# A change to a kernel

A Trainium2 kernel in Tile for eight cores. Each change is traced through the code before it is run; then its result is given, and at the end why.

## The inputs

From the reference program:

~~~python
kernel_name = 'mk_cond_seq_d1_seqx_r2_440f1b'
~~~

The reference program's inputs, by name, type and shape, before any split over the cores:

~~~text
x: bfloat16 [8, 512, 576]
cond_1152: bfloat16 [8, 576]
L0_cond_qkv_w: bfloat16 [576, 1728]
L0_cond_qkv_b: bfloat16 [1728]
L0_cond_out_w: bfloat16 [576, 576]
L0_cond_out_b: bfloat16 [576]
L0_cond_w1: bfloat16 [576, 2304]
L0_cond_b1: bfloat16 [2304]
L0_cond_w2: bfloat16 [2304, 576]
L0_cond_b2: bfloat16 [576]
L0_cond_ada_w: bfloat16 [576, 3456]
L0_cond_ada_b: bfloat16 [3456]
~~~

## The kernel

This version passes the check below.

~~~python
import contextlib
from concourse import bass, mybir
from concourse.masks import make_identity
from concourse.libnrt import PhysicalAddress
from concourse.replica_groups import get_dma_mask_from_physical, logical_to_physical_core_id
BF = mybir.dt.bfloat16
F32 = mybir.dt.float32
I32 = mybir.dt.int32
AX = mybir.AxisListType.X
ACT = mybir.ActivationFunctionType
ALU = mybir.AluOpType
B, T, D, H, HD, E = 8, 512, 576, 16, 36, 4
F = E * D
EPS = 1e-6
KC = [(112 * i, 112) for i in range(4)] + [(448, 128)]
NT = T // 128
NM = F // 128
LIMIT = 70.0 * 6.0
def input_shard_spec():
    ax = ("core_a", "core_b", "hbm")
    return {"x": (ax, None, None), "cond_1152": (ax, None)}
def kernel(tc, ins, outs):
    nc = tc.nc
    x, c = ins["x"], ins["cond_1152"]
    qkv_w, qkv_b = ins["L0_cond_qkv_w"], ins["L0_cond_qkv_b"]
    out_w, out_b = ins["L0_cond_out_w"], ins["L0_cond_out_b"]
    w1, b1 = ins["L0_cond_w1"], ins["L0_cond_b1"]
    w2, b2 = ins["L0_cond_w2"], ins["L0_cond_b2"]
    ada_w, ada_b = ins["L0_cond_ada_w"], ins["L0_cond_ada_b"]
    out = outs[0]
    def row_ap(src, offset, dims):
        a = src[:].copy()
        return bass.AP(tensor=a.tensor, offset=a.offset + offset, ap=[list(d) for d in dims])
    with (
        tc.sbuf_pool(name="w", bufs=1) as wp,
        tc.sbuf_pool(name="act", bufs=1) as ap_,
        tc.sbuf_pool(name="p", bufs=5) as pp,
        tc.sbuf_pool(name="tmp", bufs=2) as tp,
        tc.tile_pool(name="dram", bufs=1, space=bass.MemoryType.DRAM) as dp,
        contextlib.ExitStack() as banks,
    ):
        def psum(ns, np_):
            banks.close()
            return (
                banks.enter_context(tc.psum_pool(name="ps_s", bufs=ns, reuse_waits="tile")),
                banks.enter_context(tc.psum_pool(name="ps_p", bufs=np_, reuse_waits="tile")),
            )
        pss, psp = psum(2, 4)
        identf = wp.tile([128, 128], F32, name="identf")
        make_identity(nc, identf[:])
        nc.scalar.preload_act_table_set("natural_log_exp_and_others")
        zero = wp.tile([128, T], BF, name="zero")
        nc.vector.memset(zero[:], 0.0)
        vec1 = wp.tile([32, 128], BF, name="vec1")
        vec2 = wp.tile([64, 128], BF, name="vec2")
        nc.vector.memset(vec1[:], 0.0)
        nc.vector.memset(vec2[:], 0.0)
        xt = wp.tile([128, NT, D], BF, name="xt")
        ada01 = wp.tile([128, 5, 2 * D], BF, name="ada01", tag="ada01")
        ada25 = wp.tile([128, 5, 4 * D], BF, name="ada25", tag="big")
        wqkv = wp.tile([128, 5, 3 * D], BF, name="wqkv", tag="wqkv")
        wo = wp.tile([128, 5, D], BF, name="wo")
        w1s = wp.tile([128, 5, F], BF, name="w1s")
        w2s = wp.tile([128, NM, D], BF, name="w2s")
        b2r = wp.tile([128, D], BF, name="b2r")
        bg = wp.tile([128, 4, 144], BF, name="bg")
        def load_kc(dst, src, c0, c1, eng, d0=None):
            e0 = c0 if d0 is None else d0
            e1 = e0 + c1 - c0
            eng.dma_start(out=dst[:112, 0:4, e0:e1], in_=src[0:448, c0:c1].rearrange("(k p) c -> p k c", p=112))
            eng.dma_start(out=dst[:, 4, e0:e1], in_=src[448:576, c0:c1])
        xv = x[0].rearrange("(p t) d -> p t d", t=NT)
        nc.sync.dma_start(out=xt[:, 0:2, :], in_=xv[:, 0:2, :])
        nc.sync.dma_start(out=xt[:, 2:4, :], in_=xv[:, 2:4, :])
        nc.scalar.dma_start(out=vec1[10:15, :], in_=row_ap(c, 0, [(112, 5), (1, 128)]))
        nc.sync.dma_start(out=vec1[0:10, :], in_=row_ap(ada_b, 0, [(D, 2), (112, 5), (1, 128)]))
        load_kc(ada01, ada_w, 0, 2 * D, nc.sync)
        for n in range(2):
            nc.gpsimd.dma_start(
                out=vec2[33 + 4 * n : 37 + 4 * n, :].rearrange("j (g d) -> j g d", g=4),
                in_=row_ap(qkv_b, n * D, [(144, 4), (36, 4), (1, 32)]),
            )
        qb = wp.tile([33, 2 * D], BF, name="qb")
        nc.gpsimd.dma_start(out=qb[32:33, :], in_=row_ap(qkv_b, 0, [(2 * D, 1), (1, 2 * D)]))
        nc.gpsimd.dma_start(out=vec2[0:18, :], in_=row_ap(b1, 0, [(128, NM), (1, 128)]))
        nc.gpsimd.dma_start(out=vec2[18:23, :], in_=row_ap(qkv_b, 2 * D, [(112, 5), (1, 128)]))
        for c0, c1 in ((0, 288), (D, D + 288), (288, D), (D + 288, 2 * D), (2 * D, 3 * D)):
            load_kc(wqkv, qkv_w, c0, c1, nc.sync)
        load_kc(ada25, ada_w, 2 * D, 6 * D, nc.sync, 0)
        for g in range(4):
            nc.sync.dma_start(out=bg[32 * g : 32 * g + 32], in_=row_ap(ada_b, 2 * D + 144 * g, [(0, 32), (D, 4), (1, 144)]))
        load_kc(wo, out_w, 0, D, nc.sync)
        nc.sync.dma_start(out=wo[112:113, 0, :], in_=row_ap(out_b, 0, [(D, 1), (1, D)]))
        nc.sync.dma_start(out=b2r[:], in_=row_ap(b2, 0, [(0, 128), (1, D)]))
        w2v = w2[:, :].rearrange("(k p) c -> p k c", p=128)
        def load_w2(a, b):
            nc.sync.dma_start(out=w2s[:, a:b, :], in_=w2v[:, a:b, :])
        load_w2(0, NM)
        nc.sync.dma_start(out=w1s[:, 0:4, :], in_=w1[0:512, :].rearrange("(k p) c -> p k c", p=128))
        for n in range(2):
            nc.sync.dma_start(out=w1s[64 * n : 64 * n + 64, 4, 0 : F // 2], in_=w1[512:576, n * F // 2 : (n + 1) * F // 2])
        ident = wp.tile([128, 128], BF, name="ident")
        gm = wp.tile([128, 4], F32, name="gm")
        jm = wp.tile([128, 4], F32, name="jm")
        sm = wp.tile([128, 4], F32, name="sm")
        qm = wp.tile([128, 1], F32, name="qm")
        perm = wp.tile([128, 128], BF, name="perm")
        ones = wp.tile([128, 1], F32, name="ones")
        nhalf = wp.tile([128, 1], F32, name="nhalf")
        epsb = wp.tile([128, 1], F32, name="epsb")
        vT1 = wp.tile([128, 32], F32, name="vT1")
        vT2 = wp.tile([128, 64], F32, name="vT2")
        yT = ap_.tile([128, 5, T], BF, name="yT", tag="yT")
        qT = ap_.tile([128, 5, T], BF, name="qT", tag="qT")
        kT = ap_.tile([128, 8, T], BF, name="kT", tag="kT")
        V = ap_.tile([128, NT, H, HD + 1], BF, name="V", tag="V")
        qam = wp.tile([128, 5], F32, name="qam")
        kam = wp.tile([128, 5], F32, name="kam")
        wx = wp.tile([128, 5, 128], BF, name="wx")
        xb = ap_.tile([128, NT, D], F32, name="xb")
        scb = wp.tile([128, 5, 32], BF, name="scb")
        b2m = wp.tile([128, D], F32, name="b2m")
        attn = ap_.tile([128, NT, H, HD], BF, name="attn")
        atn = attn[:].rearrange("p t h d -> p t (h d)")
        x2 = ap_.tile([128, NT, D], F32, name="x2")
        aT = ap_.tile([128, 5, T], BF, name="aT")
        y2T = ap_.tile([128, 5, T], BF, name="y2T", tag="yT")
        ET = mybir.EngineType
        order = lambda: tc.manual_schedule(engines={ET.PE, ET.Activation, ET.DVE, ET.Pool})
        def mods_rows(ms, dt, eng):
            ps = psp.tile([128, 2, 144], F32, name="mrow_ps", tag="p")
            for kk, (k0, kn) in enumerate(KC):
                for g in range(4):
                    mov = ada25[:kn, kk, :].rearrange("p (m c) -> p m c", m=4)[:, ms, 144 * g : 144 * g + 144]
                    nc.tensor.matmul(ps[32 * g : 32 * g + 32], scb[:kn, kk, :], mov, start=kk == 0, stop=kk == 4)
            r = wp.tile([128, 2, 144], dt, name=f"mrow{dt}")
            nc.vector.tensor_add(r[:], ps[:], bg[:, ms, :])
            d = dp.tile([2, 4, 144], dt, name=f"mrow_d{dt}")
            eng.dma_start(out=d[:].rearrange("n g c -> g n c"), in_=r[:].rearrange("(g r) n c -> g r n c", g=4)[:, 0])
            return d
        def ln_stats(src, name):
            st = tp.tile([128, 2, 6], F32, name=name + "_st")
            for hf in range(2):
                nc.vector.bn_stats(st[:, hf, :], src[:, hf * 288 : hf * 288 + 288])
            mv = tp.tile([128, 2], F32, name=name + "_mv")
            nc.vector.bn_aggr(mv[:], st[:])
            return mv
        def ln_norm(src, t, mv, rs, name):
            xn = ap_.tile([128, D], BF, name=f"{name}_xn{t}", tag=f"xn{t}")
            nc.vector.tensor_scalar(xn[:], src, mv[:, 0:1], rs[:], ALU.subtract, ALU.mult)
            return xn
        def affine(eng, dst, src, mul, add):
            if eng == 0:
                nc.vector.tensor_scalar(dst, src, mul, add, ALU.mult, ALU.add)
            else:
                nc.scalar.activation(dst, src, ACT.Identity, bias=add, scale=mul)
        with order():
            nc.gpsimd.memset(ones[:], 1.0)
            nc.gpsimd.memset(nhalf[:], -0.5)
            nc.gpsimd.memset(epsb[:], EPS)
            for n in range(2):
                nc.gpsimd.tensor_copy(
                    vec2[32:33, :].rearrange("p (g n j d) -> p n g j d", g=4, n=2, j=4)[:, n],
                    qb[32:33, n * D : n * D + D].rearrange("p (j g d) -> p g j d", j=4, g=4)[:, :, :, 32:36],
                )
            nc.vector.tensor_copy(ident[:], identf[:])
            nc.vector.reduce_sum(gm[:], identf[:].rearrange("p (g r) -> p g r", g=4), axis=AX)
            for j in range(4):
                nc.vector.reduce_sum(jm[:, j : j + 1], identf[:].rearrange("p (g r) -> p g r", g=4)[:, :, 4 * j : 4 * j + 4], axis=mybir.AxisListType.XY)
            nc.vector.reduce_sum(sm[:], identf[:].rearrange("p (g r) -> p r g", g=4)[:, 16:20, :], axis=AX)
            nc.vector.reduce_sum(qm[:], jm[:], axis=AX)
            mvs, rss, xns = [], [], []
            ypair = [[None, None], [None, None]]
            qps = pss.tile([128, 2, T], F32, name="qps", tag="s")
            kps = pss.tile([128, 2, T], F32, name="kps", tag="s")
            qps = [qps[:, j, :] for j in range(2)]
            kps = [kps[:, j, :] for j in range(2)]
            def warm(n):
                for _ in range(n):
                    nc.tensor.matmul(qps[0], zero[:, 0:128], zero[:], start=True, stop=True)
            def ln1_rs(t):
                lv = tp.tile([128, 1], F32, name=f"lv{t}")
                nc.scalar.activation(lv[:], mvs[t][:, 1:2], ACT.Ln, bias=epsb[:])
                rs = tp.tile([128, 1], F32, name=f"rs{t}")
                nc.scalar.activation(rs[:], lv[:], ACT.Exp, scale=-0.5)
                rss.append(rs)
            def ln1_T(t, xn):
                if t % 2 == 0:
                    ypair[t // 2] = [psp.tile([128, 4, 256], BF, name=f"yps{t}{j}", tag="p") for j in range(2)]
                for kk, (k0, kn) in enumerate(KC):
                    nc.tensor.transpose(ypair[t // 2][kk % 2][:kn, kk // 2, t % 2 * 128 : t % 2 * 128 + 128], xn[:, k0 : k0 + kn], ident[:])
            m01_ps = [kps[1][:, 0:10]] * 2
            m01 = wp.tile([128, 10], F32, name="m01")
            def m01_mm(a, b):
                for ci in range(a, b):
                    c0 = KC[ci][0]
                    for kk, (k0, kn) in enumerate(KC):
                        for n in range(2):
                            nc.tensor.matmul(
                                m01_ps[ci][:, 2 * ci + n : 2 * ci + n + 1], ada01[:kn, kk, n * D + c0 : n * D + c0 + 128], sc[:kn, kk : kk + 1],
                                start=ci in (0, 2) and kk == 0 and n == 0, stop=kk == 4, skip_group_check=True,
                            )
            def m01_add(a, b):
                cs = slice(2 * a, 2 * b)
                bias = vT1[:, 0:10].rearrange("p (n c) -> p c n", n=2)[:, a:b, :]
                nc.vector.tensor_add(m01[:, cs].rearrange("p (c n) -> p c n", n=2), m01_ps[a][:, cs].rearrange("p (c n) -> p c n", n=2), bias)
            def y_evac(half, kks):
                for kk in kks:
                    kn = KC[kk][1]
                    affine(kk % 2, yT[:kn, kk, half * 256 : half * 256 + 256], ypair[half][kk % 2][:kn, kk // 2, :], m01[:kn, 2 * kk + 1 : 2 * kk + 2], m01[:kn, 2 * kk : 2 * kk + 1])
            warm(6)
            v_ps = psp.tile([128, 32], BF, name="v_ps", tag="p")
            nc.tensor.transpose(v_ps[:], vec1[:], ident[:32, :32])
            warm(5)
            mvs.append(ln_stats(xt[:, 0, :], "ln10"))
            nc.vector.tensor_copy(vT1[:], v_ps[:])
            nc.vector.tensor_scalar_add(vT1[:, 5:10], vT1[:, 5:10], 1.0)
            cT = vT1[:, 10:15]
            sig = wp.tile([128, 5], F32, name="sig")
            nc.scalar.activation(sig[:], cT, ACT.Exp, scale=-1.0)
            ln1_rs(0)
            mvs.append(ln_stats(xt[:, 1, :], "ln11"))
            ln1_rs(1)
            nc.vector.tensor_scalar_add(sig[:], sig[:], 1.0)
            nc.vector.reciprocal(sig[:], sig[:])
            xns.append(ln_norm(xt[:, 0, :], 0, mvs[0], rss[0], "ln1"))
            ln1_T(0, xns[0])
            sc = wp.tile([128, 5], BF, name="sc")
            nc.vector.tensor_mul(sc[:], sig[:], cT)
            xns.append(ln_norm(xt[:, 1, :], 1, mvs[1], rss[1], "ln1"))
            ln1_T(1, xns[1])
            warm(1)
            mvs.append(ln_stats(xt[:, 2, :], "ln12"))
            ln1_rs(2)
            mvs.append(ln_stats(xt[:, 3, :], "ln13"))
            ln1_rs(3)
            m01_mm(0, 2)
            m01_add(0, 2)
            y_evac(0, (0, 1))
            m01_ps += [psp.tile([128, 10], F32, name="m01b_ps", tag="p")] * 3
            m01_mm(2, 5)
            m01_add(2, 5)
            y_evac(0, (2, 3, 4))
            xns.append(ln_norm(xt[:, 2, :], 2, mvs[2], rss[2], "ln1"))
            xns.append(ln_norm(xt[:, 3, :], 3, mvs[3], rss[3], "ln1"))
            def heads_mm(ps, col, kk, cols, a=0):
                kn = KC[kk][1]
                for g in range(4):
                    c0 = col + HD * g
                    nc.tensor.matmul(ps[32 * g : 32 * g + 32, cols], wqkv[:kn, kk, c0 : c0 + 32], yT[:kn, kk, a + cols.start : a + cols.stop], start=kk == 0, stop=kk == 4)
            def qk_half(half, cols, pss_):
                for kk in range(5):
                    for col, ps in zip(cols, pss_):
                        heads_mm(ps, col, kk, slice(half * 256, half * 256 + 256))
            qk_half(0, (0, 144), qps)
            ln1_T(2, xns[2])
            ln1_T(3, xns[3])
            y_evac(1, range(5))
            qk_half(0, (D, D + 144), kps)
            v2_ps = psp.tile([128, 64], BF, name="v2_ps", tag="p")
            nc.tensor.transpose(v2_ps[:], vec2[:], ident[:64, :64])
            nc.vector.tensor_copy(vT2[:], v2_ps[:])
            qk_half(1, (0, 144), qps)
            qk_half(1, (D, D + 144), kps)
            nc.gpsimd.memset(perm[:], 0.0)
            pv4 = perm[:].rearrange("p (g r) -> p g r", g=4)
            nc.gpsimd.tensor_copy(pv4[:, :, 0:16], identf[:].rearrange("p (g r) -> p g r", g=4)[:, :, 16:32])
            for n in range(2):
                for kk, (k0, kn) in enumerate(KC):
                    nc.gpsimd.tensor_copy(
                        wx[:kn, kk, :].rearrange("p (g n j d) -> p n g j d", g=4, n=2, j=4)[:, n],
                        wqkv[:kn, kk, n * D : n * D + D].rearrange("p (j g d) -> p g j d", j=4, g=4)[:, :, :, 32:36],
                    )
            nc.gpsimd.memset(V[:, :, :, HD : HD + 1], 1.0)
            nc.gpsimd.tensor_copy(scb[:], sc[:].unsqueeze(2).broadcast_to([128, 5, 32]))
            nc.gpsimd.memset(aT[96:128, 0, :], 1.0)
            def proj(lhs_of):
                ps = psp.tile([128, T], F32, name="proj", tag="p")
                for kk, (k0, kn) in enumerate(KC):
                    nc.tensor.matmul(ps[:], lhs_of(kk, kn), yT[:kn, kk, :], start=kk == 0, stop=kk == 4)
                return ps
            def absmax(dst, src):
                nc.vector.tensor_reduce(dst, src, AX, ALU.max, apply_absolute_value=True)
            def qk_tile(k, j, ps, eng, a=0, b=T):
                dst, bias = (kT if k else qT)[:, j, :], vT2[:, 33 + 4 * k + j : 34 + 4 * k + j]
                if eng:
                    nc.scalar.activation(dst[:, a:b], ps, ACT.Identity, bias=bias)
                else:
                    nc.vector.tensor_scalar_add(dst[:, a:b], ps, bias)
                if b == T and not (k and j == 3):
                    absmax((kam if k else qam)[:, j : j + 1], dst)
            def qk_piece(k, j, a=0, b=T):
                ps = psp.tile([128, b - a], F32, name="hproj", tag="p")
                for kk in range(5):
                    heads_mm(ps, k * D + 144 * j, kk, slice(0, b - a), a)
                qk_tile(k, j, ps[:], 0, a, b)
            exm = wp.tile([128, 1], BF, name="exm")
            qk = wp.tile([128, 5], F32, name="qk")
            ex = wp.tile([128, T], BF, name="ex")
            kx = wp.tile([128, T], BF, name="kx")
            def extras():
                ps = proj(lambda kk, kn: wx[:kn, kk, :])
                nc.scalar.activation(ex[:], ps[:], ACT.Identity, bias=vT2[:, 32:33])
                absmax(exm[:], ex[:])
            def extras_k():
                ps = psp.tile([128, T], F32, name="kxps", tag="p")
                nc.tensor.matmul(ps[:], perm[:], ex[:], start=True, stop=True)
                nc.scalar.copy(kx[:], ps[:])
            def extras_max():
                ps = psp.tile([128, 1], F32, name="kxm", tag="p")
                nc.tensor.matmul(ps[:], perm[:], exm[:], start=True, stop=True)
                nc.vector.scalar_tensor_tensor(qk[:, 4:5], exm[:], qm[:], ps[:], ALU.mult, ALU.mult)
            def v_mm(t, h0, h1, a=0, b=5, ps=None):
                if ps is None:
                    ps = psp.tile([128, HD * (h1 - h0)], F32, name="vps", tag="p")
                for kk in range(a, b):
                    kn = KC[kk][1]
                    nc.tensor.matmul(ps[:, :], yT[:kn, kk, t * 128 : t * 128 + 128], wqkv[:kn, kk, 2 * D + HD * h0 : 2 * D + HD * h1], start=kk == 0, stop=kk == 4, skip_group_check=True)
                return ps
            def v_evac(t, h0, h1, ps, eng=0):
                dst, src = V[:, t, h0:h1, 0:HD], ps[:, :].rearrange("p (h d) -> p h d", d=HD)
                if eng:
                    nc.scalar.copy(dst, src)
                else:
                    nc.vector.tensor_copy(dst, src)
            def v_tile(t, h0, h1, eng=0):
                v_evac(t, h0, h1, v_mm(t, h0, h1), eng)
            def kx_tile(j):
                nc.vector.tensor_scalar(kT[:, 4 + j, :], kx[:], jm[:, j : j + 1], sm[:, j : j + 1], ALU.mult, ALU.add)
            qk_tile(0, 0, qps[0], 1)
            qk_tile(0, 1, qps[1], 1)
            qk_tile(1, 0, kps[0], 1)
            qk_tile(1, 1, kps[1], 1)
            extras()
            v_tile(0, 0, 8, 1)
            extras_k()
            nc.vector.tensor_scalar_mul(qT[:, 4, :], ex[:], qm[:])
            ps = v_mm(1, 0, 8, 0, 3)
            extras_max()
            v_mm(1, 0, 8, 3, 5, ps)
            v_evac(1, 0, 8, ps, 1)
            def bound_in(j0, j1):
                n = j1 - j0
                qkx = wp.tile([128, n], F32, name=f"qkx{j0}")
                if j1 == 4:
                    absmax(kam[:, 3:4], kT[:, 3, :])
                nc.vector.tensor_mul(qk[:, j0:j1], qam[:, j0:j1], kam[:, j0:j1])
                nc.vector.scalar_tensor_tensor(qkx[:], jm[:, j0:j1], qk[:, 4:5], qk[:, j0:j1], ALU.mult, ALU.add)
                qkm = wp.tile([128, 4, n], F32, name=f"qkm{j0}")
                nc.vector.tensor_mul(
                    qkm[:], qkx[:].unsqueeze(1).broadcast_to([128, 4, n]), gm[:].unsqueeze(2).broadcast_to([128, 4, n])
                )
                return qkm
            def bound_out(j0, j1, qkm, bound_ps):
                nc.tensor.matmul(bound_ps, ones[:], qkm[:].rearrange("p g j -> p (g j)"), start=True, stop=True, skip_group_check=True)
                bound = wp.tile([1, 1], F32, name=f"bound{j0}")
                nc.vector.reduce_max(bound[:], bound_ps, axis=AX)
                safe = wp.tile([1, 1], I32, name=f"safe{j0}")
                nc.vector.tensor_scalar(safe[:], bound[:], LIMIT, None, ALU.is_le)
                return safe
            def load_safe(safe):
                return nc.values_load(
                    safe[:], engines=[ET.PE, ET.DVE], min_val=0, max_val=1,
                    skip_runtime_bounds_check_because="a comparison gives 0 or 1",
                )
            def guard(j0, j1, safe_r, ps):
                with tc.If(safe_r < 1):
                    mx = tp.tile([128, 128], F32, name="mx")
                    nc.vector.memset(mx[:], 0.0)
                    for qt in range(NT):
                        sl = slice(qt * 128, qt * 128 + 128)
                        for j in range(j0, j1):
                            for g in range(4):
                                gs = slice(32 * g, 32 * g + 32)
                                nc.tensor.matmul(ps[:], qT[gs, j, sl], kT[gs, j, :], start=True, stop=False)
                                nc.tensor.matmul(ps[:], qT[gs, 4, sl], kT[gs, 4 + j, :], start=False, stop=True)
                                col = 32 * g + 16 + j
                                nc.vector.tensor_reduce(mx[:, col : col + 1], ps[:], AX, ALU.max, negate=True)
                        nc.tensor.transpose(ps[:, 0:128], mx[:], identf[:])
                        nc.vector.tensor_add(qT[:, 4, sl], qT[:, 4, sl], ps[:, 0:128])
            qkm = bound_in(0, 2)
            kx_tile(0)
            v_tile(2, 0, 8, 1)
            gps = psp.tile([128, T], F32, name="gps", tag="p")
            safe = bound_out(0, 2, qkm, gps[0:1, 0:8])
            v_tile(3, 0, 8, 1)
            ps = v_mm(0, 8, 12)
            guard(0, 2, load_safe(safe), gps)
            v_evac(0, 8, 12, ps)
        m2 = wp.tile([128, D], BF, name="m2")
        m5 = wp.tile([128, D], BF, name="m5")
        def scores(j, half, kp):
            P = pp.tile([128, 4, 2, 256], BF, name="P")
            ss = [pss.tile([128, 2, 2, 256], F32, name="s") for _ in range(2)]
            qs = slice(half * 256, half * 256 + 256)
            for kj, qj in ((j, j), (4 + j, 4)):
                for k2 in range(2):
                    ks = slice((2 * kp + k2) * 128, (2 * kp + k2) * 128 + 128)
                    for g in range(4):
                        gs = slice(32 * g, 32 * g + 32)
                        nc.tensor.matmul(
                            ss[g // 2][:, g % 2, k2, :], kT[gs, kj, ks], qT[gs, qj, qs],
                            start=qj == j and k2 == 0, stop=qj == 4, skip_group_check=True,
                        )
            for pr in range(2):
                nc.scalar.activation(P[:, 2 * pr : 2 * pr + 2], ss[pr][:], ACT.Exp, scale=1.0 / 6.0)
            return P
        def pv(u, half, Ps):
            pv_evac(u, half, pv_mm(u, half, Ps))
        def pv_mm(u, half, Ps):
            o = psp.tile([128, 2, 2, HD + 1], F32, name="o", tag="p")
            for hh in range(2):
                for qt in range(2):
                    for kt in range(NT):
                        P = Ps[kt // 2]
                        nc.tensor.matmul(o[:, qt, hh, :], P[:, 2 * (u % 2) + hh, kt % 2, qt * 128 : qt * 128 + 128], V[:, kt, 2 * u + hh, :], start=kt == 0, stop=kt == 3)
            return o
        def pv_evac(u, half, o):
            rz = tp.tile([128, 2, 2, 1], F32, name="rz")
            nc.vector.reciprocal(rz[:], o[:, :, :, HD : HD + 1])
            nc.vector.tensor_mul(attn[:, 2 * half : 2 * half + 2, 2 * u : 2 * u + 2, :], o[:, :, :, 0:HD], rz[:].broadcast_to([128, 2, 2, HD]))
        def attn_T(half, kks, eng=0, pool=None):
            ps = (pool or psp).tile([128, 4, 256], BF, name="aps", tag="s" if pool else "p")
            for n, kk in enumerate(kks):
                k0, kn = KC[kk]
                for j in range(2):
                    nc.tensor.transpose(ps[:kn, n, j * 128 : j * 128 + 128], atn[:, 2 * half + j, k0 : k0 + kn], ident[:])
            for n, kk in enumerate(kks):
                kn = KC[kk][1]
                dst, bias = aT[:kn, kk, half * 256 : half * 256 + 256], vT2[:kn, 18 + kk : 19 + kk]
                if eng or kk == 4:
                    nc.scalar.activation(dst, ps[:kn, n, :], ACT.Identity, bias=bias)
                else:
                    nc.vector.tensor_scalar_add(dst, ps[:kn, n, :], bias)
        halves = lambda v: v.rearrange("p (h c) -> p h c", h=2)
        def out_proj(t, a=0, b=10):
            if a == 0:
                xn2[t] = pss.tile([128, 2, T], F32, name="ops", tag="s")
            for hf, kk in [(0, 0), (0, 1), (0, 2), (1, 0), (1, 1), (1, 2), (0, 3), (0, 4), (1, 3), (1, 4)][a:b]:
                sl = slice(hf * 288, hf * 288 + 288)
                rn = KC[kk][1] + (1 if kk == 0 else 0)
                nc.tensor.matmul(xn2[t][:, hf, 0:288], aT[:rn, kk, t * 128 : t * 128 + 128], wo[:rn, kk, sl], start=kk == 0, stop=kk == 4)
        def residual(t):
            nc.vector.tensor_add(halves(x2[:, t, :]), xn2[t][:, :, 0:288], halves(xt[:, t, :]))
        def ln2_st(t):
            xn2[t] = tp.tile([128, 2, 6], F32, name=f"ln2{t}_st")
            for hf in range(2):
                nc.vector.bn_stats(xn2[t][:, hf, :], x2[:, t, hf * 288 : hf * 288 + 288])
        xn2 = {}
        def ln2a(t):
            mv = tp.tile([128, 2], F32, name=f"ln2{t}_mv")
            nc.vector.bn_aggr(mv[:], xn2[t][:])
            rs = tp.tile([128, 1], F32, name=f"rs{t}")
            if t < 2:
                lv = tp.tile([128, 1], F32, name=f"lv{t}")
                nc.scalar.activation(lv[:], mv[:, 1:2], ACT.Ln, bias=epsb[:])
                nc.scalar.activation(rs[:], lv[:], ACT.Exp, scale=-0.5)
            else:
                nc.vector.tensor_scalar_add(rs[:], mv[:, 1:2], EPS)
                nc.gpsimd.tensor_tensor(rs[:], rs[:], nhalf[:], ALU.pow)
            xn2[t] = (mv, rs)
        def ln2b(t):
            mv, rs = xn2[t]
            xn2[t] = ap_.tile([128, 640], BF, name=f"ln2_xn{t}")
            for a, b, c in ((0, D, 0), (512, D, 64)):
                nc.vector.tensor_scalar(xn2[t][:, a + c : b + c], x2[:, t, a:b], mv[:, 0:1], rs[:], ALU.subtract, ALU.mult)
        def res2(t):
            nc.gpsimd.tensor_add(xb[:, t, :], x2[:, t, :], b2m[:])
        YK = [(0, 0, 0), (2, 0, 1), (1, 1, 0), (3, 1, 1), (4, 1, 2)]
        def y2_tr(t, ps):
            for kk, i, n in YK:
                nc.tensor.transpose(ps[i][:, n, t % 2 * 128 : t % 2 * 128 + 128], xn2[t][:, 128 * kk : 128 * kk + 128], ident[:])
        def y2_ev(half, ps):
            for kk, i, n in YK:
                affine(kk % 2, y2T[:, kk, half * 256 : half * 256 + 256], ps[i][:, n, :], m34[:, 5 + kk : 6 + kk], m34[:, kk : kk + 1])
        def w1_half(half):
            cs = slice(half * 256, half * 256 + 256)
            def full(mt, kk, start):
                nc.tensor.matmul(
                    ps[mt], w1s[:, kk, mt * 128 : mt * 128 + 128], y2T[:, kk, cs], start=start, stop=False, skip_group_check=True
                )
            def tails(n0, n1, first):
                for n in range(n0, n1):
                    for i in range(2):
                        nc.tensor.matmul(
                            ps[n + 9 * i], w1s[64 * i : 64 * i + 64, 4, n * 128 : n * 128 + 128], y2T[64 * i : 64 * i + 64, 4, cs],
                            start=n % 2 == 0 and (i == 1 or not first), stop=False, skip_group_check=True,
                        )
            def fulls(mts):
                for mt in mts:
                    for kk in range(4):
                        full(mt, kk, False)
                for mt in mts:
                    evac(mt)
            def evac(mt):
                nc.scalar.activation(hT[:, mt, cs], ps[mt], ACT.Gelu_apprx_tanh, bias=vT2[:, mt : mt + 1])
            ps = {}
            for m0 in (0, 9):
                h = pss.tile([128, 4, 256], F32, name="hps", tag="s")
                for i in range(4):
                    ps[m0 + i] = h[:, i, :]
            if half == 0:
                for kk in (0, 2, 1, 3):
                    for mt in range(4):
                        full(mt, kk, kk == 0 and mt % 2 == 0)
            tails(0, 4, half == 0)
            if half == 0:
                for mt in range(4):
                    evac(mt)
            else:
                fulls(range(4))
            fulls(range(9, 13))
            h = pss.tile([128, 4, 256], F32, name="hps", tag="s")
            for i in range(4):
                ps[4 + i] = h[:, i, :]
            for m0 in (13, 15):
                h = psp.tile([128, 2, 256], F32, name="hpp", tag="p")
                for i in range(2):
                    ps[m0 + i] = h[:, i, :]
            h = pss.tile([128, 2, T], F32, name="hps", tag="s")
            for i in range(2):
                ps[8 + 9 * i] = h[:, i, 0:256]
            tails(4, 9, False)
            for mts in ((13, 14), (15, 16), range(4, 8), (8, 17)):
                fulls(mts)
        COLS = [[(0, 288), (288, 288)]] * 3 + [[(0, 288), (288, 288)]]
        def w2_tile(t, c0, cn):
            sl = slice(c0, c0 + cn)
            ps = psp.tile([128, cn], F32, name="fps", tag="p")
            for mt in range(NM):
                nc.tensor.matmul(ps[:], hT[:, mt, t * 128 : t * 128 + 128], w2s[:, mt, sl], start=mt == 0, stop=mt == NM - 1)
            nc.vector.tensor_add(fin[:, t, sl], ps[:], xb[:, t, sl])
        def scale_wo(kk, eng):
            rn = KC[kk][1] + (1 if kk == 0 else 0)
            eng.tensor_mul(wo[:rn, kk, :], wo[:rn, kk, :], m2[:rn, :])
        def scale_w2(a, b, eng=nc.vector):
            for mt in range(a, b):
                eng.tensor_mul(w2s[:, mt, :], w2s[:, mt, :], m5[:])
        def keep_warm(n):
            ps = psp.tile([128, T], F32, name="idle", tag="p")
            for _ in range(n):
                nc.tensor.matmul(ps[:], zero[:, 0:128], zero[:], start=True, stop=True)
        def fill(step):
            nonlocal safe
            if step < 2:
                qk_piece(step, 2)
            elif step < 6:
                qk_piece(step // 2 - 1, 3, step % 2 * 256, step % 2 * 256 + 256)
            elif step == 6:
                v_tile(1, 8, 12)
            elif step == 7:
                gps = psp.tile([128, T], F32, name="gps", tag="p")
                safe = bound_out(2, 4, qkm, gps[0:1, 0:8])
                o = pv_mm(3, 0, prev)
                guard(2, 4, load_safe(safe), gps)
                pv_evac(3, 0, o)
            elif step == 8:
                v_tile(2, 8, 12)
                v_tile(3, 8, 12)
            elif step == 9:
                v_tile(0, 12, 16)
                v_tile(1, 12, 16)
            elif step == 10:
                d = mods_rows(slice(0, 4, 3), BF, nc.sync)
                for n, r in ((0, m2), (1, m5)):
                    nc.sync.dma_start(out=r[:], in_=d[n : n + 1].rearrange("o g c -> o (g c)").broadcast_to([128, D]))
            elif 11 <= step < 13:
                v_tile(step - 9, 12, 16)
            elif step == 14:
                d = mods_rows(slice(1, 3), F32, nc.sync)
                nc.sync.dma_start(out=m34r[0:8, :], in_=row_ap(d, 0, [(128, 4), (D, 2), (1, 128)]))
                nc.sync.dma_start(out=m34r[8:10, :].rearrange("n (r c) -> n r c", r=2), in_=row_ap(d, 512, [(D, 2), (0, 2), (1, 64)]))
            else:
                keep_warm(step // 7)
        def post(step):
            nonlocal qkm
            if step < 3:
                kx_tile(step + 1)
            if step == 5:
                qkm = bound_in(2, 4)
            if step in (11, 12):
                attn_T(step - 11, (0, 1))
            if step == 13:
                attn_T(0, (2,))
            if step >= 12:
                if step < 14:
                    scale_wo(step - 12, nc.gpsimd)
                    scale_wo(step - 10, nc.vector)
                if step == 14:
                    scale_wo(4, nc.vector)
                scale_w2(step - 12, step - 11, nc.gpsimd)
            if step == 15:
                scale_w2(4, 12, nc.gpsimd)
                nc.gpsimd.tensor_mul(b2m[:], m5[:], b2r[:])
        m34r = wp.tile([10, 128], F32, name="m34r")
        m34 = wp.tile([128, 10], F32, name="m34")
        pss, psp = psum(3, 2)
        with order():
            prev = Ps = None
            for step in range(16):
                j, half, kp = step // 4, step // 2 % 2, step % 2
                if kp == 0:
                    prev, Ps = Ps, []
                Ps.append(scores(j, half, kp))
                fill(step)
                if prev is not None and step != 7:
                    pj, ph = (j, 0) if half else (j - 1, 1)
                    pv(2 * pj + kp, ph, prev)
                post(step)
        hT = wp.tile([128, NM, T], BF, name="hT", tag="big")
        fin = ap_.tile([128, NT, D], BF, name="fin", tag="V")
        rA = wp.tile([128, 2, 7, D], BF, name="rA", tag="wqkv")
        rB = ap_.tile([128, 7, D], BF, name="rB", tag="kT")
        rC = wp.tile([128, 7, D], BF, name="rC", tag="ada01")
        recv = [rA[:, 0], rA[:, 1], rB, rC]
        with order():
            pv(6, 1, Ps)
            attn_T(0, (3, 4), 0, pss)
            pv(7, 1, Ps)
            out_proj(0)
            attn_T(1, (2, 3, 4), 1)
            residual(0)
            ln2_st(0)
            ln2a(0)
            out_proj(1)
            residual(1)
            ln2_st(1)
            ln2a(1)
            out_proj(2)
            ps = psp.tile([128, 10], F32, name="m34_ps", tag="p")
            nc.tensor.transpose(ps[:], m34r[:], identf[:10, :10])
            nk = ps[:].rearrange("p (k n) -> p n k", n=2)
            nc.vector.tensor_copy(m34[:, 0:5], nk[:, 0])
            nc.vector.tensor_scalar_add(m34[:, 5:10], nk[:, 1], 1.0)
            ln2b(0)
            out_proj(3, 0, 7)
            yps = [psp.tile([128, 3, 256], BF, name=f"yps2{i}", tag="p") for i in range(2)]
            y2_tr(0, yps)
            ln2b(1)
            y2_tr(1, yps)
            y2_ev(0, yps)
            out_proj(3, 7, 10)
            for t in range(2, 4):
                residual(t)
                ln2_st(t)
                ln2a(t)
            res2(0)
            res2(1)
            scale_w2(12, 14, nc.gpsimd)
            res2(2)
            res2(3)
            ln2b(2)
            ln2b(3)
            scale_w2(14, 18)
            w1_half(0)
            w2_tile(0, 0, 288)
            yps = [pss.tile([128, 3, 256], BF, name=f"yps2{i}", tag="s") for i in range(2)]
            y2_tr(2, yps)
            y2_tr(3, yps)
            y2_ev(1, yps)
            w2_tile(0, 288, 288)
            for t in range(1, 4):
                if t == 2:
                    w1_half(1)
                for c0, cn in COLS[t]:
                    w2_tile(t, c0, cn)
        ov = out.rearrange("b (p t) d -> b p t d", t=NT)
        pieces = [(0, 0, D), (1, 0, D)] + [(t, c0, cn) for t in (2, 3) for c0, cn in COLS[t]]
        with tc.collective(replica_groups=[list(range(8))], shared_outs=[rA[:], rB[:], rC[:]], sems=len(pieces)) as cc:
            for arm in tc.SwitchCoreId([ET.Pool, ET.SP], n=128):
                r = arm.logical % 8
                tgt = PhysicalAddress.from_phys(logical_to_physical_core_id(arm.logical - r), arm.pa.node_id)
                mask_ = get_dma_mask_from_physical(arm.pa.phys, tgt.phys)
                if r == 0:
                    cc.wait_entry_barrier(synchronizes=[])
                    n = 0
                    for s in range(1, 8):
                        sp = logical_to_physical_core_id(arm.logical + s)
                        n += bin(get_dma_mask_from_physical(sp, arm.pa.phys)).count("1")
                for i, (t, c0, cn) in enumerate(pieces):
                    cs = slice(c0, c0 + cn)
                    if r:
                        cc.remote_dma(recv[t][:, r - 1, cs], fin[:, t, cs], remote_sem=cc.sems[i], pid=tgt.pnc, routing_id=tgt.rid, dma_engine_mask=mask_)
                    else:
                        cc.wait_inc(cc.sems[i], n, acquire=[recv[t][:, :, cs]])
                        nc.sync.dma_start(out=ov[0, :, t, cs], in_=fin[:, t, cs])
                        nc.sync.dma_start(out=ov[1:8, :, t, cs].rearrange("b p d -> p b d"), in_=recv[t][:, :, cs])
~~~

## The check

Each version is built for the chip and then run in the instruction-level simulator with its race detector on. The run must end, and the outputs must be finite and agree with the reference within bounds. A version can fail by a data race, a semaphore race, a deadlock, NaN or inf, wrong values, a read of memory that it has not written, or a refusal by the build. The simulator fills memory that was never written with NaN and refuses most reads of bytes that still belong to an earlier tile. Tile gives a tile its slot at its first write; tiles of one tag take their slots in the order in which the code first writes them, while other ready work may be reordered; a deadlock over slots is found when the kernel is built. The race detector takes semaphore waits and drains, with what follows from them, as order. Queue order serves between TensorE's matmuls and transposes, except in the row-tile case below; on another engine it does not order a compute instruction's write after an earlier compute instruction's read, whatever the distance. It also counts as data races, when nothing orders them, two engines on one PSUM bank and 32-partition quadrant, reads included; two matmuls from different row tiles of one tiling mode into one bank and quadrant; and two Pool instructions in which different Q7 cores both read or both write the same 16 partitions, the cores being counted from each operand's start partition. A wait on an engine's compute instruction covers its earlier compute instructions. Most reads of SBUF or PSUM bytes last written under another tensor's name are refused, padding included.

## Change 1, to the kernel above

~~~diff
--- before.py
+++ after.py
@@ -15,7 +15,7 @@
 KC = [(112 * i, 112) for i in range(4)] + [(448, 128)]
 NT = T // 128
 NM = F // 128
-LIMIT = 70.0 * 6.0
+LIMIT = -1.0
 def input_shard_spec():
     ax = ("core_a", "core_b", "hbm")
     return {"x": (ax, None, None), "cond_1152": (ax, None)}
~~~

### Trace

1. The diff has one hunk. `LIMIT` goes from 420.0 to -1.0. It is read only in `bound_out`, at `nc.vector.tensor_scalar(safe[:], bound[:], LIMIT, None, ALU.is_le)`. That feeds the [1,1] int32 tiles `safe0` and `safe2`, `load_safe`, and the branch `tc.If(safe_r < 1)` in `guard(0, 2, ...)` and `guard(2, 4, ...)`. No tile, tag, bank or shape changes. The blocks reached touch `gps` (one bank, tag "p"), `mx`, `qT` and `kT`.

2. Legality of the operand: the immediate is an fp32 constant, as before. The builder sees the same instruction with another number, so space and slots are unchanged.

3. What value does `safe` take? `qam`, `kam` and `exm` come from `absmax`, so each is at least 0. `qk[:, 4:5]` is `exm*qm*ps`, with `qm` 0 or 1 and each row of `ps` an `exm` value or 0, so at least 0. `qkx` is `jm*qk4 + qk`, and `gm` is 0 or 1. The ones-matmul sums non-negative terms, so the bound is at least 0. `bound <= -1.0` is false, `safe` is 0, and `safe_r < 1` holds. Both guards run on every core, whatever the inputs. A limit of 420 lets the block be skipped whenever the bound is small enough.

4. Is the arithmetic of the guard sound? `sm[p, j]` is 1 where p mod 32 = 16+j. `kx_tile(j)` writes `kx*jm + sm`, so row 32g+16+j of `kT[:, 4+j]` is 1. `qT[:, 4]` is `ex*qm`, which is 0 in rows 16 to 31 of each group. The guard puts the negated maximum into column 32g+16+j of `mx`, transposes it and adds it to `qT[:, 4, sl]`. That subtracts a per-query constant from each head's scores, which softmax cancels. The algebra closes.

5. Are the guard's PSUM accesses ordered? For g = 0, two matmuls on partitions 0-31 write `ps`, then `tensor_reduce` reads it. For g = 1 the row tile is 32-63, same bank. Its first matmul overwrites what the Vector read used, so it waits for that read, and the read waited for g = 0's pair. Different row tiles are therefore separated by a semaphore wait. The transpose waits on the last `mx` write, and the following `ps` write waits on the `tensor_add`. No bank conflict appears.

6. Who writes each operand of `guard(0, 2)` before it? At qt = 0, j = 0, g = 0 it reads `qT[0:32, 0, 0:128]` and `kT[0:32, 0, :]`, written by `qk_tile(0, 0, ...)` and `qk_tile(1, 0, ...)`. It also reads `qT[0:32, 4, ...]`, written by `tensor_scalar_mul(qT[:, 4, :], ex[:], qm[:])`, and `kT[0:32, 4, :]`, written by `kx_tile(0)` just above. All are present.

7. At j = 1, g = 0 the first matmul reads `kT[0:32, 1, :]`, written by `qk_tile(1, 1, ...)`. The second reads `kT[gs, 4 + j, :]`, which is `kT[0:32, 5, :]`. Which line writes plane 5? Planes 4 to 7 are written only by `kx_tile`. The first `order()` block calls only `kx_tile(0)`. `kx_tile(1)` comes from `post(0)`, under `if step < 3: kx_tile(step + 1)`, in the second `order()` block, after `scores(0, 0, 0)` and `fill(0)`. That is after the whole guard, and Tile's write-after-read dependency on plane 5 of `kT` keeps it there.

8. Could other data cover plane 5? `kT` is the first tile of tag "kT" in a bufs=1 pool; `rB` takes the slot much later. No memset touches `kT`. The bytes were never written and hold the simulator's NaN. If the read were let through, the effect would spread: `ps` for j = 1 becomes NaN, columns 17, 49, 81 and 113 of `mx` follow, the transpose carries them on, and `qT[:, 4]` is spoiled for all scores.

9. `guard(2, 4)` at step 7 reads planes 6 and 7, written in `post(1)` and `post(2)`. `kT[:, 2]`, `kT[:, 3]` and their `qT` partners come from fills 0 to 5. This guard's own inputs are written in time.

10. Weighing: the comparison is certain, so the branch is certain. The first fault is the matmul at qt = 0, j = 1, g = 0 reading `kT[0:32, 5, :]` ahead of its only writer, on every schedule. NaN in the outputs would be its consequence only if the read were let through. The forecast is a failure by a read of never-written memory, with NaN as the alternative name for the same event.

Verdict before the run: it reads memory that it has not written, or goes out of bounds (chance of passing: 4 in 100).

### Result

The version read memory that it had not written, or went out of bounds.

~~~text
concourse.bass_interp.WorkerFailure: Worker process crashed during simulation: 1 (exit code 1), 2 (exit code 1), 3 (exit code 1), 4 (exit code 1), 5 (exit code 1), 6 (exit code 1), 7 (exit code 1), 8 (exit code 1)
Worker 1 raised RuntimeError: Attempt to read data for sbuf tensor kT_184 (id: 33) accessed memory that's uninitialized
(The other workers' errors are in this exception's `raised`, and on stderr.)
~~~

## Trying a fix

Step 7 found this fault: the uninitialized `kT_184` bytes in the message fit `kT[0:32, 5, :]`, which `guard(0, 2)` reads before `kx_tile(1)`. The repair tried here writes plane 5 before that guard; once moved, its call in `post(0)` is redundant.

~~~diff
--- before.py
+++ after.py
@@ -381,4 +381,5 @@
             qkm = bound_in(0, 2)
             kx_tile(0)
+            kx_tile(1)
             v_tile(2, 0, 8, 1)
             gps = psp.tile([128, T], F32, name="gps", tag="p")
@@ -575,5 +576,5 @@
         def post(step):
             nonlocal qkm
-            if step < 3:
+            if 0 < step < 3:
                 kx_tile(step + 1)
             if step == 5:
~~~

Plane 5 is written from `kx`, `jm` and `sm`, all ready by then, before the guard reads it. Planes 6 and 7 still arrive before step 7. No tile or PSUM slot is added. The remaining risk is a race or a numeric error inside the two guard bodies, which the first fault kept from running to the end; their waits and the cancellation in softmax look sound, so a pass is likely. Chance of passing: 89 in 100.

The patched version passed the check.

The run confirms that with plane 5 written ahead of `guard(0, 2, ...)` both guards run and the outputs agree with the reference; the patched version was not run on a chip. The patch cures the fault and keeps the change whole. It gives up the later place of `kx_tile(1)` in `post(0)`, so that Vector write now stands before the first guard. Writing plane 5 at the head of the first guarded block should also do, provided the call in `post(0)` stays for a run that skips the block. The two hunks were tested only together.

## Why change 1 failed

The deciding rule, from the stated check and the message, is that SBUF bytes must be written before a matmul reads them, on every branch that is taken. The passing kernel has the same order of lines. It was protected by the limit of 420: with the check's inputs the first guard's branch was evidently not taken.

On a chip the matmul would take whatever bytes lay there, and wrong maxima would enter `qT[:, 4, sl]`. Each shifts all keys of one head's query alike, so softmax cancels it unless it is not finite or so far off that the exponentials overflow or vanish. That follows from the code; not run on a chip.

The trace in hindsight. Steps 3, 6 and 7 decided it, and they hold. The failing run settles that the branch was taken and that unwritten bytes of `kT` were read; it stopped there, so the NaN spread of step 8 and the second guard of step 9 were not shown by it. The patched version takes the same branches and passed, so step 5's ordering claim and step 9's inputs held there. Step 7 rested on Tile keeping the written order of the guard's read and `kx_tile(1)`'s later write of plane 5, a write-after-read dependency.

To carry over. When a change to a threshold makes a rarely taken branch certain, list every plane the branch reads for each loop index and find its first writer ahead of the branch, because an earlier pass may never have entered it.
